# A change to a kernel

A Trainium2 kernel in Tile for eight cores. Each change is traced through the code before it is run; then its result is given, and at the end why.

## The inputs

From the reference program:

~~~python
kernel_name = 'mk_xattn_seq_d1_seqx_r2_4d67ff'
~~~

The reference program's inputs, by name, type and shape, before any split over the cores:

~~~text
x: bfloat16 [8, 224, 512]
ctx_1024: bfloat16 [8, 750, 512]
L0_xattn_Wq: bfloat16 [512, 512]
L0_xattn_bq: bfloat16 [512]
L0_xattn_Wk: bfloat16 [512, 512]
L0_xattn_bk: bfloat16 [512]
L0_xattn_Wv: bfloat16 [512, 512]
L0_xattn_bv: bfloat16 [512]
L0_xattn_Wo: bfloat16 [512, 512]
L0_xattn_bo: bfloat16 [512]
L0_xattn_gamma: bfloat16 [512]
L0_xattn_beta: bfloat16 [512]
~~~

## The kernel

This version passes the check below.

~~~python
import numpy as np
from concourse import mybir
import concourse.bass as bass
from concourse.replica_groups import get_dma_mask_from_physical, logical_to_physical_core_id
from concourse.libnrt import PhysicalAddress
BF = mybir.dt.bfloat16
F32 = mybir.dt.float32
ACT = mybir.ActivationFunctionType
ALU = mybir.AluOpType
B8 = ("core_a", "core_b", "hbm")
def input_shard_spec():
    return {"x": (B8, None, None), "ctx_1024": (B8, None, None)}
def kernel(tc, ins, outs):
    nc = tc.nc
    x, ctx = ins["x"], ins["ctx_1024"]
    out = outs[0]
    Wq, Wk, Wv, Wo = (ins["L0_xattn_W" + n] for n in "qkvo")
    bq, bk, bv, bo = (ins["L0_xattn_b" + n] for n in "qkvo")
    gamma, beta = ins["L0_xattn_gamma"], ins["L0_xattn_beta"]
    H, D, NK, KT = 16, 32, 750, 6
    QO, QN = (0, 128), (128, 96)
    OVER = KT * 128 - NK
    PIECES = ((0, 0, 512), (1, 0, 256), (1, 256, 512))
    MK = 4
    SLOT = 2304
    SCALE = 1.0 / float(np.sqrt(np.float32(D)))
    with (
        tc.tile_pool(name="sb", bufs=1) as sb,
        tc.tile_pool(name="work", bufs=2) as wk,
        tc.tile_pool(name="psS", bufs=3, space=bass.MemoryType.PSUM) as psS,
        tc.tile_pool(name="psP", bufs=2, space=bass.MemoryType.PSUM) as psP,
    ):
        c2 = ctx[:, :, :].rearrange("b s d -> (b s) d")
        x2 = x[:, :, :].rearrange("b s d -> (b s) d")
        cT = sb.tile([128, 4, KT * 128], BF, name="cT")
        xT = sb.tile([128, 4, 224], BF, name="xT")
        WT = {n: sb.tile([128, 4, 512], BF, name="WT" + n) for n in "qkvo"}
        xin = sb.tile([128, 2, 512], BF, name="xin")
        w0 = {n: sb.tile([128, 512], BF, name="w0" + n) for n in "qk"}
        brow = sb.tile([8, 128], BF, name="brow")
        for i, bb in enumerate((bq, bk)):
            nc.gpsimd.dma_start(out=brow[4 * i : 4 * i + 4, :], in_=bb[:].rearrange("(t p) -> t p", p=128))
        nc.sync.dma_start(out=w0["k"][:], in_=Wk[0:128, :])
        nc.scalar.dma_start(out=xin[:, 0, :], in_=x2[0:128, :])
        nc.scalar.dma_start(out=xin[0:96, 1, :], in_=x2[128:224, :])
        nc.sync.dma_start(out=w0["q"][:], in_=Wq[0:128, :])
        for i, lo in enumerate((0, 256, NK - 256)):
            nc.sync.dma_start_transpose(out=cT[:, :, 256 * i : 256 * i + 256], in_=c2[lo : lo + 256, :])
        nc.sync.dma_start_transpose(out=WT["k"][:, :, 128:512], in_=Wk[128:512, :])
        nc.sync.dma_start_transpose(out=WT["q"][:, :, 128:512], in_=Wq[128:512, :])
        nc.sync.dma_start_transpose(out=WT["v"][:], in_=Wv[:, :])
        bvb = sb.tile([128, 512], BF, name="bvb")
        gab = sb.tile([128, 512], BF, name="gab")
        beb = sb.tile([128, 512], BF, name="beb")
        nc.sync.dma_start(out=bvb[:], in_=bv[:].partition_broadcast(128))
        nc.sync.dma_start_transpose(out=WT["o"][:], in_=Wo[:, :])
        nc.sync.dma_start(out=gab[:], in_=gamma[:].partition_broadcast(128))
        nc.sync.dma_start(out=beb[:], in_=beta[:].partition_broadcast(128))
        nc.scalar.preload_act_table_set("natural_log_exp_and_others")
        warm = sb.tile([128, 512], BF, name="warm")
        nc.vector.memset(warm[:], 0.0)
        ident = sb.tile([128, 128], BF, name="ident")
        nc.gpsimd.memset(ident[:], 0.0)
        nc.gpsimd.affine_select(
            out=ident[:], in_=ident[:], compare_op=ALU.not_equal, fill=1.0, base=0,
            pattern=[[-1, 128]], channel_multiplier=1,
        )
        bor = sb.tile([128, 512], BF, name="bor")
        e0 = sb.tile([128, 128], BF, name="e0")
        nc.gpsimd.memset(bor[:], 0.0)
        nc.gpsimd.memset(e0[:], 0.0)
        nc.gpsimd.memset(e0[0:1, :], 1.0)
        nc.gpsimd.dma_start(out=bor[0:1, :], in_=bo[:].unsqueeze(0))
        ones = sb.tile([128, 2, 32], BF, name="ones")
        nc.vector.memset(ones[:], 1.0)
        nc.vector.memset(ones[0:OVER, 1, :], 0.0)
        every = [sb.tile([n, 8, 512], BF, name=f"every{c}") for c, n in enumerate(QN)]
        for e in every:
            nc.gpsimd.memset(e[:], 0.0)
        Va = sb.tile([128, KT, 512], BF, name="Va")
        P = sb.tile([128, 4 * KT, 4, 224], BF, name="P")
        KTt = sb.tile([128, 4, KT * 128], BF, name="KTt")
        QT = sb.tile([128, 4, 224], BF, name="QT")
        bias = sb.tile([128, 8], F32, name="bias")
        epst = sb.tile([128, 1], F32, name="epst")
        nc.vector.memset(epst[:], 1e-5)
        R = sb.tile([128, 4, 224], F32, name="R")
        OT = sb.tile([128, 4, 224], BF, name="OT")
        wps = psP.tile([128, 512], F32, name="mm")
        for i in range(5):
            nc.tensor.matmul(wps[:], warm[:, 0:128], warm[:], start=True, stop=True)
        def t_x():
            ps = psP.tile([128, 4, 224], BF, name="mm")
            for a in range(2):
                n = QN[a]
                for c in range(4):
                    nc.tensor.transpose(
                        ps[:, c, QO[a] : QO[a] + n], xin[0:n, a, c * 128 : (c + 1) * 128], ident[0:n, 0:n]
                    )
            nc.vector.tensor_copy(xT[:, 0:2, :], ps[:, 0:2, :])
            nc.scalar.copy(xT[:, 2:4, :], ps[:, 2:4, :])
        def t_w0(n):
            ps = psP.tile([128, 4, 128], BF, name="mm")
            for c in range(4):
                nc.tensor.transpose(ps[:, c, :], w0[n][:, c * 128 : (c + 1) * 128], ident[:])
            nc.vector.tensor_copy(WT[n][:, :, 0:128], ps[:])
        def t_bias():
            ps = psP.tile([128, 16], BF, name="mm")
            nc.tensor.transpose(ps[:, 0:8], brow[:], ident[0:8, 0:8])
            nc.vector.tensor_copy(bias[:], ps[:, 0:8])
        def q_proj(m):
            ps = psP.tile([128, 224], F32, name="mm")
            for c in range(4):
                nc.tensor.matmul(
                    ps[:], WT["q"][:, c, m * 128 : (m + 1) * 128], xT[:, c, :], start=(c == 0), stop=(c == 3)
                )
                yield 224
            nc.vector.tensor_scalar(QT[:, m, :], ps[:], bias[:, m : m + 1], None, ALU.add)
        def k_proj(m, lo, n):
            ps = psP.tile([128, n], F32, name="mm")
            ks = slice(lo, lo + n)
            for c in range(4):
                nc.tensor.matmul(
                    ps[:], WT["k"][:, c, m * 128 : (m + 1) * 128], cT[:, c, ks], start=(c == 0), stop=(c == 3)
                )
                yield n
            nc.vector.tensor_scalar(KTt[:, m, ks], ps[:], bias[:, 4 + m : 5 + m], None, ALU.add)
        def v_proj(kt):
            ps = psP.tile([128, 512], F32, name="mm")
            for c in range(4):
                nc.tensor.matmul(
                    ps[:], cT[:, c, kt * 128 : (kt + 1) * 128], WT["v"][:, c, :], start=(c == 0), stop=(c == 3)
                )
                yield 512
            nc.vector.tensor_tensor(Va[:, kt, :], ps[:], bvb[:], ALU.add)
            if kt == MK:
                nc.gpsimd.memset(Va[0:OVER, kt, :], 0.0)
        def s_unit(m, lo, hi, o=0, n=224):
            k = hi - lo
            ps = [psS.tile([128, 2, 512], F32, name="S") for _ in range(2)]
            for kt in range(lo, hi):
                for j in range(4):
                    r = slice(32 * j, 32 * j + 32)
                    nc.tensor.matmul(
                        ps[j // 2][:, j % 2, (kt - lo) * n : (kt - lo + 1) * n],
                        KTt[r, m, kt * 128 : (kt + 1) * 128],
                        QT[r, m, o : o + n],
                        start=True,
                        stop=True,
                    )
            for h in range(2):
                nc.scalar.activation(
                    P[:, m * KT + lo : m * KT + hi, 2 * h : 2 * h + 2, o : o + n].rearrange("p i j q -> p j i q"),
                    ps[h][:, :, 0 : k * n].rearrange("p j (i q) -> p j i q", q=n),
                    ACT.Exp,
                    scale=SCALE,
                )
        accs = {}
        def late_psum():
            return psS.tile([128, 2, 512], F32, name="S")[:, 0, :]
        def pv(m, o=0, n=224, late=False):
            acc = late_psum() if late else psP.tile([128, 512], F32, name="mm")
            acc = acc[:, 0 : 2 * n].rearrange("p (z q) -> p z q", z=2)
            accs[m, o] = acc
            summed = Zs.get(m)
            passes = [(0, kt) for kt in range(KT)] + ([(1, None)] if summed else [(1, kt) for kt in range(KT) if kt != MK])
            passes += [(1, MK)]
            for i, (z, kt) in enumerate(passes):
                for j in range(4):
                    h = 4 * m + j
                    if kt is None:
                        p = summed[:, j, o : o + n]
                    else:
                        p = P[:, m * KT + kt, j, o : o + n]
                    nc.tensor.matmul(
                        acc[32 * j : 32 * j + 32, z, :],
                        ones[:, int(kt == MK), :] if z else Va[:, kt, 32 * h : 32 * h + 32],
                        p,
                        start=(i == 0),
                        stop=(kt == KT - 1 or i == len(passes) - 1),
                        skip_group_check=True,
                    )
                yield n
        Zs = {}
        def psum_pool(m, u):
            if u == 0:
                Zs[m] = wk.tile([128, 4, 224], BF, name="za")
            i = m * KT + 2 * u
            if u == 0:
                nc.gpsimd.tensor_tensor(Zs[m][:], P[:, i], P[:, i + 1], ALU.add)
            elif u == 1:
                b = wk.tile([128, 4, 224], BF, name="zb")
                nc.gpsimd.tensor_tensor(b[:], P[:, i], P[:, i + 1], ALU.add)
                nc.vector.tensor_tensor(Zs[m][:], Zs[m][:], b[:], ALU.add)
            else:
                nc.vector.tensor_tensor(Zs[m][:], Zs[m][:], P[:, i + 1], ALU.add)
        def norm(m, o=0, n=224):
            acc = accs[m, o]
            r = R[:, m, o : o + n]
            nc.scalar.activation(r, acc[:, 1, :], ACT.Ln)
            nc.scalar.activation(r, r, ACT.Exp, scale=-1.0)
            nc.vector.tensor_tensor(OT[:, m, o : o + n], acc[:, 0, :], r, ALU.mult)
        ys, zs = {}, {}
        def out_proj(ch, ms, first=False, last=False):
            n, o = QN[ch], QO[ch]
            if first:
                zs[ch] = late_psum()
            z = zs[ch][0:n, :]
            if first:
                nc.tensor.matmul(z, ident[0:n, 0:n], xin[0:n, ch, :], start=True, stop=False)
                nc.tensor.matmul(z, e0[:, 0:n], bor[:], start=False, stop=False)
            for m in ms:
                nc.tensor.matmul(z, OT[:, m, o : o + n], WT["o"][:, m, :], start=False, stop=(last and m == ms[-1]))
        def layernorm(ch):
            n = QN[ch]
            z = zs[ch][0:n, :]
            st = wk.tile([128, 6], F32, name="st")
            mv = wk.tile([128, 2], F32, name="mv")
            rs = wk.tile([128, 1], F32, name="rs")
            t = wk.tile([128, 512], F32, name="t")
            nc.vector.bn_stats(st[0:n], z)
            nc.vector.bn_aggr(mv[0:n], st[0:n])
            nc.scalar.activation(rs[0:n], mv[0:n, 1:2], ACT.Ln, bias=epst[0:n])
            nc.scalar.activation(rs[0:n], rs[0:n], ACT.Exp, scale=-0.5)
            nc.vector.scalar_tensor_tensor(t[0:n], z, mv[0:n, 0:1], gab[0:n], ALU.subtract, ALU.mult)
            y = sb.tile([n, 512], BF, name=f"y{ch}")
            ys[ch] = y
            for _, a, b in (p for p in PIECES if p[0] == ch):
                nc.vector.scalar_tensor_tensor(y[:, a:b], t[0:n, a:b], rs[0:n], beb[0:n, a:b], ALU.mult, ALU.add)
        E = mybir.EngineType
        def run(g):
            for _ in g:
                pass
        def chain(*gs):
            for g in gs:
                yield from g
        def fill(g, budget):
            while budget > 0:
                c = next(g, None)
                if c is None:
                    return
                budget -= c
        with tc.manual_schedule(engines={E.PE, E.Activation, E.DVE}):
            t_w0("k")
            t_x()
            t_w0("q")
            t_bias()
            run(q_proj(0))
            run(k_proj(0, 0, 256))
            order = [k_proj(0, 256, 256), k_proj(0, 512, 256), k_proj(1, 0, 384), k_proj(1, 384, 384), q_proj(1), v_proj(0), k_proj(2, 0, 384), k_proj(2, 384, 384)]
            order += [q_proj(2), v_proj(1), k_proj(3, 0, 384), k_proj(3, 384, 384), q_proj(3), v_proj(2), v_proj(3)]
            order += [v_proj(4), v_proj(5), pv(0), pv(1)]
            g = chain(*order)
            sums = []
            for m in range(4):
                for u in range(3):
                    s_unit(m, 2 * u, 2 * u + 2)
                    fill(g, SLOT)
                    if m < 3:
                        sums.append((m, u))
                    if len(sums) > 2:
                        psum_pool(*sums.pop(0))
            for q in sums:
                psum_pool(*q)
            run(g)
            norm(0)
            norm(1)
            run(pv(2, 0, 128, late=True))
            norm(2, 0, 128)
            out_proj(0, [0], first=True)
            run(pv(3, 0, 128))
            norm(3, 0, 128)
            out_proj(0, [1, 2])
            run(pv(2, 128, 96, late=True))
            norm(2, 128, 96)
            out_proj(0, [3], last=True)
            layernorm(0)
            run(pv(3, 128, 96))
            norm(3, 128, 96)
            out_proj(1, [0, 1, 2], first=True)
            out_proj(1, [3], last=True)
            layernorm(1)
        with tc.collective(replica_groups=[list(range(8))], shared_outs=[e[:] for e in every], sems=len(PIECES)) as cc:
            for arm in tc.SwitchCoreId([E.Pool], n=128):
                base = arm.logical - arm.logical % 8
                rank = arm.logical % 8
                phys = [logical_to_physical_core_id(base + r) for r in range(8)]
                if rank == 0:
                    cc.wait_entry_barrier(synchronizes=[e[:] for e in every])
                    total = sum(get_dma_mask_from_physical(p, phys[0]).bit_count() for p in phys[1:])
                    for (ch, a, b), sem in zip(PIECES, cc.sems):
                        cc.wait_inc(sem, total, acquire=[every[ch][:, :, a:b]])
                else:
                    to = PhysicalAddress.from_phys(phys[0])
                    for (ch, a, b), sem in zip(PIECES, cc.sems):
                        cc.remote_dma(
                            every[ch][:, rank, a:b], ys[ch][:, a:b], remote_sem=sem, pid=to.pnc, routing_id=to.rid,
                            dma_engine_mask=get_dma_mask_from_physical(phys[rank], phys[0]),
                        )
        for ch, a, b in PIECES:
            o, n = QO[ch], QN[ch]
            if a == 0:
                nc.scalar.dma_start(out=out[0, o : o + n, :], in_=ys[ch][:])
            nc.sync.dma_start(out=out[1:8, o : o + n, a:b].rearrange("r p f -> p r f"), in_=every[ch][:, 1:8, a:b])
~~~

## The check

Each version is built for the chip and then run in the instruction-level simulator with its race detector on. The run must end, and the outputs must be finite and agree with the reference within bounds. A version can fail by a data race, a semaphore race, a deadlock, NaN or inf, wrong values, a read of memory that it has not written, or a refusal by the build. The simulator fills memory that was never written with NaN and refuses most reads of bytes that still belong to an earlier tile. Tile gives a tile its slot at its first write; tiles of one tag take their slots in the order in which the code first writes them, while other ready work may be reordered; a deadlock over slots is found when the kernel is built.

## Change 1, to the kernel above

~~~diff
--- before.py
+++ after.py
@@ -75,8 +75,8 @@
         nc.vector.memset(ones[:], 1.0)
         nc.vector.memset(ones[0:OVER, 1, :], 0.0)
         every = [sb.tile([n, 8, 512], BF, name=f"every{c}") for c, n in enumerate(QN)]
-        for e in every:
-            nc.gpsimd.memset(e[:], 0.0)
+        nc.gpsimd.memset(every[0][:, 1:8, :], 0.0)
+        nc.vector.memset(every[1][:, 1:8, :], 0.0)
         Va = sb.tile([128, KT, 512], BF, name="Va")
         P = sb.tile([128, 4 * KT, 4, 224], BF, name="P")
         KTt = sb.tile([128, 4, KT * 128], BF, name="KTt")
@@ -182,18 +182,20 @@
                     )
                 yield n
         Zs = {}
-        def psum_pool(m, u):
-            if u == 0:
-                Zs[m] = wk.tile([128, 4, 224], BF, name="za")
-            i = m * KT + 2 * u
-            if u == 0:
-                nc.gpsimd.tensor_tensor(Zs[m][:], P[:, i], P[:, i + 1], ALU.add)
-            elif u == 1:
-                b = wk.tile([128, 4, 224], BF, name="zb")
-                nc.gpsimd.tensor_tensor(b[:], P[:, i], P[:, i + 1], ALU.add)
-                nc.vector.tensor_tensor(Zs[m][:], Zs[m][:], b[:], ALU.add)
-            else:
-                nc.vector.tensor_tensor(Zs[m][:], Zs[m][:], P[:, i + 1], ALU.add)
+        Zb = {}
+        def z_sum(U):
+            for m in range(3):
+                i, k = m * KT, U - 3 * m
+                if k == 1:
+                    Zs[m] = sb.tile([128, 4, 224], BF, name=f"za{m}")
+                    nc.vector.tensor_tensor(Zs[m][:], P[:, i], P[:, i + 1], ALU.add)
+                elif k == 2:
+                    Zb[m] = sb.tile([128, 4, 224], BF, name=f"zb{m}")
+                    nc.gpsimd.tensor_tensor(Zb[m][:], P[:, i + 2], P[:, i + 3], ALU.add)
+                elif k == 3:
+                    nc.vector.tensor_tensor(Zs[m][:], Zs[m][:], P[:, i + 5], ALU.add)
+                elif k == 4:
+                    nc.vector.tensor_tensor(Zs[m][:], Zs[m][:], Zb[m][:], ALU.add)
         def norm(m, o=0, n=224):
             acc = accs[m, o]
             r = R[:, m, o : o + n]
@@ -251,17 +253,11 @@
             order += [q_proj(2), v_proj(1), k_proj(3, 0, 384), k_proj(3, 384, 384), q_proj(3), v_proj(2), v_proj(3)]
             order += [v_proj(4), v_proj(5), pv(0), pv(1)]
             g = chain(*order)
-            sums = []
             for m in range(4):
                 for u in range(3):
                     s_unit(m, 2 * u, 2 * u + 2)
                     fill(g, SLOT)
-                    if m < 3:
-                        sums.append((m, u))
-                    if len(sums) > 2:
-                        psum_pool(*sums.pop(0))
-            for q in sums:
-                psum_pool(*q)
+                    z_sum(3 * m + u)
             run(g)
             norm(0)
             norm(1)
~~~

### Trace

1. The diff, hunk by hunk.
 - Hunk 1: the Pool memset of both whole `every` tiles becomes a Pool memset of `every[0][:, 1:8, :]` (128 partitions) and a Vector memset of `every[1][:, 1:8, :]` (96 partitions). Row 0 of both tiles is no longer written here.
 - Hunk 2: `psum_pool` becomes `z_sum(U)`. The `wk` tags `za`, `zb` (2 slots each) become six `sb` tiles `za0..2`, `zb0..2`. The first pair add moves from Pool to Vector, and the order of the additions changes.
 - Hunk 3: the `sums` queue and its drain loop go; `z_sum(3 * m + u)` follows each `fill`.

2. Row 0 of `every`. Does anything read these bytes, which now would be NaN? The local reader is `in_=every[ch][:, 1:8, a:b]`, which starts at row 1. The remote writes go to `every[ch][:, rank, a:b]` in the branch where rank is 1 to 7, and their source is `ys[ch][:, a:b]`. Output row 0 comes from `ys[ch][:]`. The remaining mentions are `shared_outs=[e[:] ...]`, `synchronizes=[e[:] ...]` and `acquire=[every[ch][:, :, a:b]]`. These name ranges for ordering and move no data in the printed lines. Row 0 therefore has no data reader.

3. Rows 1 to 7 on cores that receive nothing. A core of rank 3 still executes the final store of `every[ch][:, 1:8, a:b]`. Chunk 0 reads partitions 0 to 127 written by the Pool memset; chunk 1 reads partitions 0 to 95, columns 0:256 and 256:512, written by the Vector memset. All those bytes are zeros, so the store is finite there. On rank 0 seven senders overwrite rows 1 to 7.

4. Can the Vector memset of `every[1]` on rank 0 land after a remote write? Previously it sat on Pool, the engine that executes the collective arms. Now it is on another engine; as before, a semaphore is needed. The collective declares `shared_outs=[e[:] for e in every]`, so the memset is an earlier tracked write to a tile the collective claims; write-after-write tracking covers every engine and produces the wait. The barrier line also names both tiles in `synchronizes`. How the ready signal is lowered is not printed. In addition, the memset precedes the whole attention computation on Vector, and `layernorm(1)` runs much later on every core. The declared ordering of `shared_outs` is what closes it, not this distance.

5. Legality of that memset. It is a VectorE write into SBUF, bf16, start partition 0, 96 partitions, 7 * 512 = 3584 contiguous elements per partition from byte offset 1024. The address is aligned for the dtype. It lies before `tc.manual_schedule`, next to the `ones` memset, with which it shares no bytes. Closed.

6. `z_sum` by hand. Calls come with U = 0..11.
 - U=0: k is 0, -3, -6; nothing.
 - U=1: m=0, k=1: `za0` = P[0] + P[1]. Unit 0 (`lo`=0, `hi`=2) wrote kt 0 and 1.
 - U=2: k=2: `zb0` = P[2] + P[3], written by unit 1.
 - U=3: k=3: `za0` += P[5], written by unit 2 with kt 4 and 5.
 - U=4: m=0, k=4: `za0` += `zb0`; then m=1, k=1: `za1` = P[6] + P[7], written at U=3.
 - U=7: `za1` gets `zb1`, and `za2` starts from P[12] + P[13].
 - U=10: `za2` += `zb2`, the last work. U=11: k for m=2 is 5; nothing.
 Each `Zs[m]` sums kt 0, 1, 2, 3, 5. The mask pass `passes += [(1, MK)]` adds kt 4 separately through `ones[:, 1, :]`. No term is lost or counted twice.

7. Does `pv` see a finished `Zs[m]`? `summed = Zs.get(m)` is evaluated when the generator first runs, possibly inside a `fill`. A matmul traced before the last add would read a partial sum. The cost before `pv(0)` is: two K pieces at 1024 (2048); K1 3072; Q1 896; V0 2048; K2 3072; Q2 896; V1 2048; K3 3072; Q3 896; V2 to V5 8192. The total is 26240. One fill takes at least 2304 if work remains and overshoots by at most 511, so at most 2815. After the eight fills U=0..7 at most 22520 has been consumed, still below 26240. `pv(0)` therefore starts after U=7, when `za0` (finished at U=4) and `za1` (finished at U=7) are both complete. `pv(1)` comes later still. `pv(2)` is called after the loop, past U=10. `pv(3)` finds no entry and uses the five P blocks, as its list provides.

8. Ordering among the engines. `zb` is written on Pool and read on Vector at k=4; `za` is written on Vector and read by TensorE; P is written by ScalarE. These are all tile accesses, and Tile tracks them. Vector's consecutive updates of `za` are read-after-write on one engine, which the Trainium skill's VectorE page says its DRAIN does not make safe; the tracked dependency supplies the wait. At U=4 the `za0` update is followed by `za1`, a different tile.

9. Deadlock. PE, Activation and DVE keep the written order. At U=4 Vector waits for `zb0` on Pool, which needs P[2], P[3] from the exps of U=1. Those exps need only scores traced before. At U=1 Vector's add needs the exp of unit 0. Every wait points backwards in the written order, so PE waiting on a Vector evacuation of a `mm` slot waits on something that can finish. Pool's wait at the entry barrier comes after `zb2` in the data flow: `ys` depends on `zb2` through `pv(2)`, and Pool is not under the manual schedule. Could the scheduler put rank 0's barrier wait ahead of `zb2` on Pool? The arms, scheduled as one block, read `ys` in the sending arms, so the block depends on `ys` and hence on `zb2`. Closed.

10. Tags and slots. The names `za0`..`zb2` are distinct, as with `every{c}` and `y{ch}`, so bufs=1 gives each its own slot. None is reused, so the removed `wk` rotation leaves no release behind to wait for. Growth is 6 * 1792 - 4 * 1792 = 3584 bytes per partition; P at 43008 bytes dominates a total of about 130 KiB against about 208 KiB usable. Closed.

11. Operands. The adds are bf16 SBUF `[128, 4, 224]` with both inputs starting in partition 0. Pool touches no PSUM, and tensor_tensor on Pool was already used for these shapes. The rounding order changes slightly: (P0+P1)+P5+(P2+P3), still four bf16 additions of positive numbers, with relative error of the same size.

12. Weighing. No certain fault appears. The riskiest new access is the Vector memset of `every[1]` against the remote writes; `shared_outs=[e[:] for e in every]` closes it, and the unwritten row 0 is never a data source. The partial-sum question is closed by the count 22520 < 26240. The forecast is a pass.

Verdict before the run: it passes the check (chance of passing: 86 in 100).

### Result

The version passed the check.

## Why change 1 passed

A near version deadlocked:

~~~text
concourse.bass_interp.DeadlockException: Deadlock detected!
Tile za_400 (needed by I-401, InstTensorTensor from kernel.py::191) is waiting for a slot of tag 'za' (without tag= or offset=, a tile's tag is its name) of pool 'work' (bufs=2); all of that tag's slots are held by za_257, za_330.
Tile mm_437 (needed by I-438, InstMatmult from kernel.py::131) is waiting for a slot of tag 'mm' (without tag= or offset=, a tile's tag is its name) of pool 'psP' (bufs=2); all of that tag's slots are held by mm_396, mm_417.
If the tiles on a line above must be live at the same time, raise bufs= for their tag or give some of them another tag.
[cut]
~~~

From that version to this one:

~~~diff
--- before.py
+++ after.py
@@ -188,8 +188,8 @@
                 i, k = m * KT, U - 3 * m
                 if k == 1:
-                    Zs[m] = wk.tile([128, 4, 224], BF, name="za")
+                    Zs[m] = sb.tile([128, 4, 224], BF, name=f"za{m}")
                     nc.vector.tensor_tensor(Zs[m][:], P[:, i], P[:, i + 1], ALU.add)
                 elif k == 2:
-                    Zb[m] = wk.tile([128, 4, 224], BF, name="zb")
+                    Zb[m] = sb.tile([128, 4, 224], BF, name=f"zb{m}")
                     nc.gpsimd.tensor_tensor(Zb[m][:], P[:, i + 2], P[:, i + 3], ALU.add)
                 elif k == 3:
~~~

The easiest place to break was a slot wait on Vector, whose order is fixed by `tc.manual_schedule`. The line that prevents it is `Zs[m] = sb.tile([128, 4, 224], BF, name=f"za{m}")`: three names, three slots, no release to wait for.

The near version wrote `wk.tile(..., name="za")`, with bufs=2. At U=7 the third `za` (`za_400`) needs a slot while `za_257` and `za_330` hold both. The first is free only after `pv(0)`. The eight fills up to U=7 yield 19072 columns; `pv(0)` starts after 26240. At that point `v_proj(2)` is half done, so its Vector evacuation is written after the `za_400` add. PE can fill `mm_396` and `mm_417` (likely `v_proj(2)` and `v_proj(3)`), then `mm_437`, likely `v_proj(4)`, waits for an evacuation behind the stalled add. `pv(0)` is behind that matmul, so the cycle closes.

The original kernel had the same two-slot tag. There the third `za` was first written on Pool, which is not under the manual schedule, and Vector's adds into it came after the loop, past all the `v_proj` evacuations that the fills had traced.

The deciding rule, a tile waits for a free slot of its tag, is in the message. The near version yields no program for a chip.

The trace in hindsight. The forecast was right. Step 10 decided it: "so bufs=1 gives each its own slot", which with step 9's order leaves Vector no slot wait in `z_sum`. The trace did not work out how two slots would fail, and step 12 ranked the memset as riskiest, while the near run shows the `za` slots were.

Recounted: 26240 columns, 22520 bound (19072 actual), `pv(0)` first advanced at U=10, 3584 bytes of growth.

Step 9's "scheduled as one block" for the arms, and step 4's reliance on how `shared_outs` orders the memset, rest on unprinted builder behaviour. The pass settles both for the checker only; on a chip they are not run.

To carry over. When the first write of a rotating tile moves to an engine in a manual schedule, count the live tiles of its tag at that write, and check that the release of the oldest does not depend, through another tag's slots, on later work of the same engine.
